# A change to a kernel

A Trainium2 kernel in raw Bass. Each change is traced through the code before it is run; then its result is given, and at the end why.

## The inputs

From the reference program:

~~~python
kernel_name = 'mk_macaron_d1_jaxref_r4_9efb2f'
~~~

The reference program's inputs, by name, type and shape:

~~~text
L0_attn_x: float32 [4, 512, 1024]
L0_attn_wq_a: float32 [384, 1024]
L0_attn_q_norm_w: float32 [384]
L0_attn_wq_b: float32 [6144, 384]
L0_attn_wkv_a: float32 [192, 1024]
L0_attn_kv_norm_w: float32 [128]
L0_attn_wkv_b: float32 [8192, 128]
L0_attn_wo: float32 [1024, 4096]
L0_ffn_router_w: float32 [8, 1024]
L0_ffn_router_b: float32 [8]
L0_ffn_A: float32 [8, 16, 1024]
L0_ffn_Bm: float32 [8, 1024, 16]
~~~

## The kernel

This version passes the check below. Parts that the changes do not touch are left out, as marked.

~~~python
from contextlib import ExitStack
import concourse.bass as bass
from concourse import mybir
ALU = mybir.AluOpType
ACT = mybir.ActivationFunctionType
F32 = mybir.dt.float32
F32R = mybir.dt.float32r
AX_X = mybir.AxisListType.X
P = 128
MASKED = -1.0e30
LN_EPS = 1e-5
RMS_EPS = 1e-6
def build_macaron(nc, x, wzkv, qnorm, kvnorm, wqn, wpe, wk, wv, wo, ra, rb, bm,
                  c_ident, c_mask, c_tri, c_tok, c_pos, kept_out, kept_q, out):
    TOK, D = x.shape
    SEQ = c_pos.shape[2]
    NPAIR = TOK // SEQ // 2
    NT = 2 * SEQ // P
    HT = NT // 2
    PAIR = 2 * SEQ
    KD = D // P
    NH, _, QL = wqn.shape
    KQ = QL // P
    L = wk.shape[2]
    RO = c_tok.shape[2]
    ZK = QL + L + RO
    NG = NH // 2
    E = rb.shape[0]
    R = (ra.shape[1] - E) // E
    ER = E * R
    RA = E + ER
    NS = SEQ // P
    HALF = 512
# ... lines 34 to 45 left out
    F0 = [0, NT, 3 * NT]
    NF = [NT, 2 * NT, NT]
# ... lines 48 to 63 left out
    with ExitStack() as ctx:
        def sb(name, shape, dt=F32):
            return ctx.enter_context(nc.sbuf_tensor(name, shape, dt))
        def sem(name):
            return ctx.enter_context(nc.semaphore(name))
        xacc = sb("xacc", [P, NT, D])
# ... lines 70 to 72 left out
        lat = sb("lat", [P, 2, NT, L], F32R)
# ... lines 74 to 78 left out
        qn_bc = sb("qn_bc", [P, QL])
        kvn_bc = sb("kvn_bc", [P, L])
        rb_bc = sb("rb_bc", [P, E])
        neg_half = sb("neg_half", [P, 2])
        def views(name, size, dt):
            buf = sb(name, [P, size], dt)
            def cut(start, *dims):
                n = 1
                for d in dims:
                    n *= d
                assert start + n <= size
                ap = buf[:, start:start + n]
                names = "abcd"[:len(dims)]
                if len(dims) > 1:
                    ap = ap.rearrange(f"p ({' '.join(names)}) -> p {' '.join(names)}",
                                      **{c: d for c, d in zip(names, dims)})
                return ap
            return cut
        W0 = 2 * KD * ZK
        W1 = W0 + 2 * KD * RA
        W2 = W1 + 2 * D
# ... lines 100 to 106 stand in the diff
        w_out = arena(0, 2, 2, D)
        pT = arena(4 * D, 2, NS, SEQ)
        w_pe = arena(W0, 2, QL)
        rope_r = arena(W0 + 2 * QL, 2, SEQ)
        w_q = arena(W0 + 2 * QL + 2 * SEQ, 2, 2, QL)
        A0 = W0 + 2 * QL + 2 * SEQ + 4 * QL
        assert A0 + 2 * SEQ == X0
        qT = [arena(A0, 2, PAIR), arena(X0 + 2 * PAIR, 2, PAIR)]
        qst = [arena(X0 + PAIR, PAIR), arena(8 * D, PAIR)]
        oT = arena(X0 + 4 * PAIR, 2, 2, 2, SEQ // 2)
        assert 8 * D + 2 * SEQ == W0
# ... lines 118 to 124 stand in the diff
        xn = [stage(S1, D), stage(S2, D)]
        hb = stage(S1 + D, NT, RA)
        s_bm = stage(S2 + D, D)
        zr = stage(S2 + D, ZK)
# ... lines 129 to 134 stand in the diff
        assert 3 * QL + 2 * L <= S0
        rope_f = stage(S0, 3, SEQ)
        prob = [stage(S1, poff(0, NS)), stage(S1 + poff(0, NS), poff(1, NS))]
        s_wv = stage(S2, 2, L)
        s_wo = stage(S2 + 2 * L, 2, D)
        xpre = sb("xpre", [P, D])
        assert NB * ZK <= S1 - D and 2 * SEQ == D
        stats = sb("stats", [P, 2, 2, 6])
        mom = sb("mom", [P, NT, 4])
        mom_pre = sb("mom_pre", [P, NT, 4])
        lgt = sb("lgt", [P, 3, NT, E])
        rank = sb("rank", [P, NT, E])
        gsc = sb("gsc", [P, 3, NT])
        cmp = sb("cmp", [P, 2, HT, E, E])
        hw = sb("hw", [P, HT, ER])
        ssq = sb("ssq", [P, 2, 2])
        rms = sb("rms", [P, 2])
        rtmp = sb("rtmp", [P, 2, RO])
        negmax = sb("negmax", [P, 2, NS])
        rowsum = sb("rowsum", [P, 2, NS])
        rrec = sb("rrec", [P, 2, NS])
        def pre(t):
            return [xpre[:, :], pos_tab[:, :, :].rearrange("p a n -> p (a n)"), stage(S1 - D, D)][t]
        def x_of(s, i):
            src = source(s, i)
            return pre(src[1]) if isinstance(src, tuple) else xacc[:, src, :]
        ps = ctx.enter_context(nc.psum_tensor("ps", [P, 8, HALF], F32))
        ZH = ZK // 2
# ... lines 163 to 169 stand in the diff
        def bout(f):
            return ps[:, 3:5, :] if f >= F0[2] + 2 and f % 2 == 0 else ps[:, 5:7, :]
        bhw = ps[:, 7, :]
        bt = ps[:, 7, :]
        def by_head(ap):
            return ap.rearrange("p (t h s) -> p h t s", h=2, s=HQ)
        def by_tile(ap):
            return ap.rearrange("p (t s) -> p t s", s=HQ)
        def bank_s(i):
            return ps[:, i % 2, :]
        def bank_t(i):
            return ps[:, 2 + i % 2, :]
        bank_pv = ps[:, 4, :]
        bank_q = ps[:, 5, :]
        def bank_y(j):
            return ps[:, 6 + j % 2, :]
        def bank_m(name, first):
            return bank_y({"m1": 0, "m3": 1}[name]) if first and name in ("m1", "m3") else bank_q
        ident_in = sem("ident_in")
        gate_in = sem("gate_in")
        consts_in = sem("consts_in")
        vec_const = sem("vec_const")
        half_ready = sem("half_ready")
        settled = sem("settled")
        ra_in = sem("ra_in")
        bm_in = sem("bm_in")
        wl_in = [sem(f"wl_in{n}") for n in range(NB)]
        wl_hi = sem("wl_hi")
# ... lines 198 to 203 stand in the diff
        bm_hi = sem("bm_hi")
        bm_lo = sem("bm_lo")
        x_in = [sem(f"x_in{j}") for j in range(NT)]
        ln_chain = sem("ln_chain")
        xm_in = sem("xm_in")
        pre_chain = sem("pre_chain")
        ln_rstd = sem("ln_rstd")
        xn_ready = sem("xn_ready")
        xt_done = sem("xt_done")
        xt_hi = sem("xt_hi")
        xt_lo = sem("xt_lo")
        h_done = sem("h_done")
        gate_chain = sem("gate_chain")
        gate_exp = sem("gate_exp")
        hw_ready = sem("hw_ready")
        hwt_done = sem("hwt_done")
        hwt_hi = sem("hwt_hi")
        hwt_lo = sem("hwt_lo")
        ffn_done = sem("ffn_done")
        ffn_added = sem("ffn_added")
# ... lines 224 to 269 left out
        def lat_at(s, i):
# ... lines 271 to 274 left out
            return [s * KD + k for k in at.get(i, ())]
# ... lines 276 to 309 left out
        def q_events(p, last, first=False):
# ... lines 311 to 365 left out
        def out_weights_back(eng, g, half):
            s = slice(half * HALF, (half + 1) * HALF)
# ... lines 368 to 371 left out
        def _(sp):
            def load_ra():
                sp.dma_start(s_ra, ra.rearrange("(k p) n -> p k n", p=P)).then_inc(ra_in, 16)
# ... lines 375 to 379 left out
            def load_lat(n):
                used = n - NB + 1 if n % KD >= NB else n // KD * KD
# ... lines 382 to 384 left out
                buf = n % KD % NB
                sp.dma_start(s_lat[:, buf, :], wzkv_k[:, n % KD, :]).then_inc(wl_in[buf], 16)
# ... lines 387 to 514 left out
            def attention(p):
                sp.wait_ge(wl_hi, (p + 1) * KD)
                sp.wait_ge(wl_lo, (p + 1) * KD)
# ... lines 518 to 528 left out
            def store(s, i):
                sp.wait_ge(ffn_added, F0[s] + i + 1)
# ... lines 531 to 546 left out
            sp.wait_ge(ra_hi, 1)
            sp.wait_ge(ra_lo, 1)
# ... lines 549 to 552 left out
            for h in range(2):
                own = slice(HQ * h, HQ * h + HQ)
# ... lines 555 to 557 left out
            for n in range(NB, KD):
# ... lines 559 to 564 left out
            load_lat(KD)
            load_lat(KD + 1)
            sp.wait_ge(ra_hi, 2)
            sp.wait_ge(ra_lo, 2)
            load_x(1, NT + 2)
            load_lat(KD + 2)
            for t in range(NT):
# ... lines 572 to 575 left out
                if t in (0, 1, 2, 4, 5):
                    load_lat(KD + {0: 3, 1: 4, 2: 5, 4: 6, 5: 7}[t])
# ... lines 578 to 587 left out
            sp.wait_ge(ffn_added, F0[2] + NT)
            sp.dma_start(outt[2 * NT - 1, :, HALF:D], xacc[:, target(2, NT - 1), HALF:D]).then_inc(stored[NT - 1], 16)
# ... lines 590 to 593 left out
        def _(pe):
            def products(dst, passes, start=True, stop=True, skip=False):
                for n, (w, m) in enumerate(passes):
                    last = nc.tensor.matmul(dst, w, m, start=start and n == 0,
                                            stop=stop and n == len(passes) - 1, skip_group_check=skip)
                return last
            def three(w_hi, w_lo, m_hi_, m_lo_):
                return [(w_hi, m_hi_), (w_hi, m_lo_), (w_lo, m_hi_)]
            def turn_x(u, left):
                pe.wait_ge(xn_ready, u + 1)
                if left:
                    pe.wait_ge(xt_hi, left)
                    pe.wait_ge(xt_lo, left)
                for k in range(KD):
                    last = nc.tensor.transpose(bx(u)[:, k * P:(k + 1) * P], xn[u % 2][:, k * P:(k + 1) * P], ident[:, :])
                last.then_inc(xt_done, 1)
            def ffn_up(f, u, k0=0, k1=KD):
                if k0 == 0:
                    pe.wait_ge(xt_hi, u + 1)
                    pe.wait_ge(xt_lo, u + 1)
                    if f:
# ... lines 615 to 623 stand in the diff
                pe.wait_ge(hw_ready, c + 1)
                if c:
                    pe.wait_ge(hwt_hi, c)
                    pe.wait_ge(hwt_lo, c)
                for t in range(HT):
                    last = nc.tensor.transpose(bhw[:, t * P:(t + 1) * P], hw[:, t, :], ident[:, :])
                last.then_inc(hwt_done, 1)
            def ffn_down(f):
                if f % HT == 0:
                    pe.wait_ge(hwt_hi, f // HT + 1)
                    pe.wait_ge(hwt_lo, f // HT + 1)
                before = f - 1 if f >= F0[2] + 3 else 0 if f == F0[2] + 2 else f
                if before:
                    pe.wait_ge(ffn_added, before)
                t = f % HT
                hT = [hwT[:, part, t * P:(t + 1) * P] for part in range(2)]
                for n in range(2):
                    s = slice(n * HALF, (n + 1) * HALF)
                    last = products(bout(f)[:, n, :], three(hT[0], hT[1], w_bm[:, 0, s], w_bm[:, 1, s]))
                    if f == F0[2] + NF[2] - 1 and n == 0:
                        last.then_inc(half_done, 1)
                last.then_inc(ffn_done, 1)
            def latents(n, u, k0, k1):
# ... lines 647 to 652 left out
                for k in range(k0, k1):
                    for c, (xp, wp) in enumerate(((0, 0), (0, 1), (1, 0))):
                        for half in range(2):
                            last = nc.tensor.matmul(bzs[half], xnT[:, b, xp, k * P:(k + 1) * P],
                                                    w_lat[:, wp, k, half * ZH:(half + 1) * ZH],
                                                    start=(k == 0 and c == 0), stop=(k == KD - 1 and c == 2))
                if k1 == KD:
# ... lines 660 to 668 left out
            def ffn_step(s, i):
                f, u = F0[s] + i, U0[s] + i
                if s == 0 and i == NF[0] - 1:
                    ffn_up(f, u, 0, 4)
                    ffn_down(f - 6)
                    ffn_up(f, u, 4, KD)
                    ffn_down(f - 5)
                    turn_x(u + 1, u)
                    ffn_down(f - 4)
                    return
                if s and i >= 6 and i % HT == 2:
                    ffn_up(f, u, 0, 6)
                    ffn_down(f - 6)
                    ffn_up(f, u, 6, KD)
                else:
                    ffn_up(f, u)
                if i + 2 < NF[s]:
                    turn_ffn(s, i + 2)
                if i >= 5 and i % HT == 1:
                    if s and i == 5:
                        pe.wait_ge(y_added, all_y(s - 1))
                    turn_h(f // HT - 1)
                if i == 5:
                    pe.wait_ge(bm_hi, s + 1)
                    pe.wait_ge(bm_lo, s + 1)
                    return
                if s == 0:
                    if i == 6:
                        ffn_down(f - 6)
                elif i % HT != 1:
                    ffn_down(f - 5)
                if i == NF[s] - 1 and LAT[s]:
                    turn_x(u + 1, u)
                if i == NF[s] - 1:
                    ffn_down(f - 4)
            def turn_ffn(s, i):
                turn_x(U0[s] + i, U0[s] + i - 1 if i > 1 else 0)
            def rest_of_ffn(s, j):
                if j == 0:
                    turn_h((F0[s] + NF[s]) // HT - 1)
                else:
                    ffn_down(F0[s] + NF[s] - 5 + j)
            def lat_step(s, j):
                p = lat_pair(s)
                n, u = p * NT + j, U0[s] + NF[s] + j
                if j == 0:
                    pe.wait_ge(wl_hi, (p + 1) * KD)
                    pe.wait_ge(wl_lo, (p + 1) * KD)
                    pe.wait_ge(h_read, F0[s] + NF[s])
# ... lines 718 to 721 left out
                if j == NT - 3:
                    pe.wait_ge(lat_hi, 4 * (p * NT + HT))
                    pe.wait_ge(lat_lo, 4 * (p * NT + HT))
                    pe.wait_ge(ffn_added, F0[s] + NF[s])
# ... lines 726 to 728 left out
                latents(n, u, 6, KD)
# ... lines 730 to 733 left out
                if j == 1:
                    pe.wait_ge(hwt_hi, (F0[s] + NF[s]) // HT)
                    pe.wait_ge(hwt_lo, (F0[s] + NF[s]) // HT)
                if j:
                    turn_latents(n - 1)
            def first_body(s):
# ... lines 740 to 761 left out
                latents(n, u, 6, KD)
# ... lines 763 to 830 left out
            def fill(p, g, name, ev):
# ... lines 832 to 836 left out
                if name[0] == "q":
# ... lines 838 to 841 left out
                    s = slice(b * SEQ, (b + 1) * SEQ)
                    passes = []
                    for c in range(KQ):
                        cs = slice(c * P, (c + 1) * P)
                        passes += three(w_q[:, h, 0, cs], w_q[:, h, 1, cs], zT[:, 0, c, s], zT[:, 1, c, s])
                    products(bank_q, passes).then_inc(q_full, 1)
                elif name[0] == "p":
# ... lines 849 to 853 left out
                    s = slice(b * SEQ + c0, b * SEQ + c1)
                    passes = []
                    for c in range(KQ):
                        cs = slice(c * P, (c + 1) * P)
                        passes += three(w_pe[:, 0, cs], w_pe[:, 1, cs], zT[:, 0, c, s], zT[:, 1, c, s])
                    products(bank_q[:, c0:c1], passes).then_inc(q_full, 1)
# ... lines 860 to 872 left out
            def scores(p, g, k, i, first, last):
# ... lines 874 to 887 left out
                qs = slice((4 * u + i) * P, (4 * u + i + 1) * P)
                ks = slice(b * SEQ, b * SEQ + keys_of(u, i))
                dst = bank_s(i)[:, 0:keys_of(u, i)]
                products(dst, three(qT[b][:, 0, qs], qT[b][:, 1, qs], keyT[:, 0, ks], keyT[:, 1, ks])
                         + [(qst[b][:, qs], ropeT[:, 0, ks]), (qst[b][:, qs], ropeT[:, 1, ks])])\
# ... lines 893 to 903 left out
            def values(n, k, first):
# ... lines 905 to 911 left out
                for j in range(count):
                    t = b * NS + j
                    s = slice(max(0, 2 * j - 4 * u) * P, SEQ)
                    last = products(bank_pv[:, s], three(lat[:, 0, t, :], lat[:, 1, t, :], pT[:, 0, j, s], pT[:, 1, j, s]),
                                    start=(j == 0), stop=(j == count - 1))
                last.then_inc(pv_done, 1)
            def output(p, g, k, j, first, last):
# ... lines 919 to 932 left out
                ts = slice(j % 2 * P, (j % 2 + 1) * P)
                hs = slice(half * HALF, (half + 1) * HALF)
                passes = []
                for h in range(2):
                    passes += three(oT[:, k % 2, 0, h, ts], oT[:, k % 2, 1, h, ts], w_out[:, h, 0, hs], w_out[:, h, 1, hs])
                products(bank_y(j), passes).then_inc(y_done, 1)
# ... lines 939 to 967 left out
            def drained(p, s):
# ... lines 969 to 971 left out
                def up(i):
                    ffn_up(F0[s] + i, U0[s] + i)
# ... lines 974 to 989 left out
                pe.wait_ge(ra_hi, s + 1)
                pe.wait_ge(ra_lo, s + 1)
# ... lines 992 to 1017 left out
            pe.wait_ge(ra_hi, 1)
            pe.wait_ge(ra_lo, 1)
            for i in range(NF[0]):
                ffn_step(0, i)
            lat_steps(0)
            attention(0)
            for i in range(5, NF[1]):
                ffn_step(1, i)
            lat_steps(1)
            attention(1)
            for i in range(5, NF[2]):
                ffn_step(2, i)
            pe.wait_ge(hwt_lo, (F0[2] + NF[2]) // HT - 1)
            pe.wait_ge(h_read, F0[2] + NF[2])
            keep_clock(12, bt)
            rest_of_ffn(2, 0)
            keep_clock(8, ps[:, 2, :])
            for j in range(1, 5):
                rest_of_ffn(2, j)
        @block.scalar
        def _(act):
            def hi(dst, src):
# ... lines 1040 to 1046 stand in the diff
            def normalise(u, src, m):
                act.wait_ge(ln_rstd, u + 1)
                if u > 1:
                    act.wait_ge(xt_done, u - 1)
                nc.scalar.activation(xn[u % 2], src, ACT.Identity, bias=m[:, 3:4], scale=m[:, 2:3]).then_inc(xn_ready, 1)
            def norm_ffn(s, i):
                if taken_early(s, i) and i > NT:
                    act.wait_ge(x_in[i - NT], 32)
                normalise(U0[s] + i, x_of(s, i), mom_of(s, i))
            def norm_lat(s, j):
                normalise(U0[s] + NF[s] + j, xacc[:, slot_of(lat_pair(s), j), :], mom[:, j])
            def turned_x(u):
                act.wait_ge(xt_done, u + 1)
                hi(xnT[:, u % 2, 0, :], bx(u)).then_inc(xt_hi, 1)
            def turned_ffn(s, i):
                if i >= 2:
                    act.wait_ge(h_done, F0[s] + i - 1)
                turned_x(U0[s] + i)
            def turned_lat(s, j):
                if j >= 2:
                    act.wait_ge(zk_done, lat_pair(s) * NT + j - 1)
                else:
                    act.wait_ge(h_done, F0[s] + NF[s] + j - 1)
# ... lines 1070 to 1078 stand in the diff
                act.wait_ge(wl_in[buf], 16 * (before + 1))
                hi(w_lat[:, 0, n % KD, :], s_lat[:, buf, :]).then_inc(wl_hi, 1)
            def gates(c):
                act.wait_ge(gate_chain, c * GATE_STEPS + 3)
                ts = slice((c % 2) * HT, (c % 2 + 1) * HT)
                nc.scalar.activation(lgt[:, 1, ts], lgt[:, 0, ts], ACT.Exp).then_inc(gate_exp, 1)
            def turned_h(c):
                act.wait_ge(hwt_done, c + 1)
                if c:
                    act.wait_ge(ffn_done, HT * c)
                hi(hwT[:, 0, :], bhw).then_inc(hwt_hi, 1)
            def keep_latents(n):
                act.wait_ge(zk_done, n + 1)
                if n:
                    act.wait_ge(zck_ready, n)
                for half in range(2):
                    hi(zr[:, half * ZH:(half + 1) * ZH], bzs[half]).then_inc(z_read, 1)
            def squares(n):
# ... lines 1097 to 1102 stand in the diff
                nc.scalar.activation(junk[:, 0:L], zr[:, QL:QL + L], ACT.Square, scale=float(L ** -0.5),
                                     accum_out=ssq[:, 0, 1:2]).then_inc(ssq_ready, 1)
            def latents(n):
                t = n % NT
                act.wait_ge(zckt_done, n + 1)
                ts = slice(t * P, (t + 1) * P)
                hi(lat[:, 0, t, :], zck[:, QL:QL + L]).then_inc(lat_hi, 1)
                hi(zT[:, 0, :, ts], bt[:, 0:QL].rearrange("p (k t) -> p k t", k=KQ)).then_inc(lat_hi, 1)
                hi(keyT[:, 0, ts], bt[:, QL:QL + P]).then_inc(lat_hi, 1)
                hi(ropeT[:, 0, ts], bkk(n)).then_inc(lat_hi, 1)
            def ffn_step(s, i):
                c = (F0[s] + i) // HT
                if s == 1 and i == NF[s] - 1:
                    norm_lat(s, 0)
                keep_h(F0[s] + i)
                if i + 2 < NF[s]:
                    turned_ffn(s, i + 2)
                if i >= 5 and i % HT == 1:
                    turned_h(c - 1)
                if s == 0 and i == NF[s] - 1:
                    norm_lat(s, 0)
                if i % HT == 3:
                    gates(c)
                if LAT[s] and i == NF[s] - 1:
                    turned_lat(s, 0)
                if i == 0:
                    split_bm(s)
                if i + 3 < NF[s]:
                    norm_ffn(s, i + 3)
                if LAT[s] and i == NF[s] - 1:
                    norm_lat(s, 1)
                if s == 1 and i == 5:
                    act.wait_ge(y_done, all_y(0))
                for n in lat_at(s, i):
                    lat_weights(n)
            def lat_step(s, j):
# ... lines 1139 to 1143 left out
                if j == 1:
                    turned_h((F0[s] + NF[s]) // HT - 1)
# ... lines 1146 to 1237 left out
            def read_fill(p, g, name, ev, first=False):
# ... lines 1239 to 1259 left out
                hi(dst, src).then_inc(q_act, 1)
# ... lines 1261 to 1268 left out
            def turned(n, k, i):
                count = blocks_of(k % 2, i)
                act.wait_ge(pt_done, 4 * n + i + 1)
                hi(pT[:, 0, 0:count, i * P:(i + 1) * P],
                   bank_t(i)[:, 0:count * P].rearrange("p (j s) -> p j s", s=P)).then_inc(pt_hi, 1)
            def valued(n, k):
                act.wait_ge(pv_done, n + 1)
                hi(oT[:, k % 2, 0].rearrange("p h (t s) -> p h t s", s=HQ), by_head(bank_pv)).then_inc(o_hi, 1)
            def split_wpe(p, g):
                act.wait_ge(wpe_in, 16 * (p * NG + g + 1))
                hi(w_pe[:, 0, :], s_wpe.rearrange("p k n -> p (k n)")).then_inc(wpe_hi, 1)
# ... lines 1280 to 1311 left out
            def drained(p, s):
# ... lines 1313 to 1323 left out
                for i in range(5):
                    keep_h(F0[s] + i)
                    turned_ffn(s, i + 2)
                    if i == 3:
                        gates((F0[s] + i) // HT)
# ... lines 1329 to 1339 left out
                    lat_step(s, j)
            split_ra(0)
            norm_ffn(0, 0)
            turned_ffn(0, 0)
            norm_ffn(0, 1)
            norm_ffn(0, 2)
            turned_ffn(0, 1)
            for i in range(NF[0]):
                ffn_step(0, i)
            lat_steps(0)
            attention(0)
            for i in range(5, NF[1]):
                ffn_step(1, i)
            lat_steps(1)
            attention(1)
            for i in range(5, NF[2]):
                ffn_step(2, i)
            turned_h((F0[2] + NF[2]) // HT - 1)
        @block.vector
        def _(dve):
            def lo(dst, src, part):
# ... lines 1361 to 1367 stand in the diff
                    nc.vector.bn_stats(st[:, half, :], xs[:, half * HALF:(half + 1) * HALF]).then_inc(chain, 1)
                dve.wait_ge(chain, 3 * n + 2)
                nc.vector.bn_aggr(m[:, 0:2], st).then_inc(chain, 1)
            def mom_ffn(s, i):
                if s == 0:
                    dve.wait_ge(x_in[i], 16)
                else:
                    dve.wait_ge(y_added, y_final(s - 1, i))
                moments(chain_n(U0[s] + i), x_of(s, i), mom[:, i], ln_chain)
            def mom_early(g, k):
                n, t = early_tile(g, k)
                dve.wait_ge(xm_in, 16 * (n + 1))
                moments(n, xpre[:, :], mom_pre[:, t], pre_chain)
            def mom_lat(s, j):
                dve.wait_ge(ffn_added, F0[s] + NF[s] - NT + j + 1)
                moments(chain_n(U0[s] + NF[s] + j), xacc[:, slot_of(lat_pair(s), j), :], mom[:, j], ln_chain)
            def turned_x(u):
                dve.wait_ge(xt_hi, u + 1)
                lo(xnT[:, u % 2, 1, :], bx(u), xnT[:, u % 2, 0, :]).then_inc(xt_lo, 1)
            def gates(c, stage_):
                first = (0, 3, 8, GATE_STEPS)
                step = [first[stage_]]
                base = c * GATE_STEPS
                def link(ins):
                    step[0] += 1
                    ins.then_inc(gate_chain, 1)
                    dve.wait_ge(gate_chain, base + step[0])
                V = nc.vector
                ts = slice((c % 2) * HT, (c % 2 + 1) * HT)
                logit, ex, gate = (lgt[:, i, ts] for i in range(3))
                top, total, scale = (gsc[:, i, ts] for i in range(3))
# ... lines 1399 to 1405 stand in the diff
                    link(V.tensor_reduce(top, logit, AX_X, ALU.max))
                    link(V.tensor_tensor(logit, logit, per_tile(top), ALU.subtract))
                if stage_ == 1:
                    dve.wait_ge(gate_exp, c + 1)
                    mine = ex.rearrange("p t (e a) -> p t e a", a=1).to_broadcast([P, HT, E, E])
                    other = ex.rearrange("p t (a e) -> p t a e", a=1).to_broadcast([P, HT, E, E])
                    before = tri[:, :, :].rearrange("p (a e) f -> p a e f", a=1).to_broadcast([P, HT, E, E])
                    link(V.tensor_tensor(cmp[:, 0], other, mine, ALU.is_gt))
                    link(V.tensor_tensor(cmp[:, 1], other, mine, ALU.is_equal))
                    link(V.tensor_tensor(cmp[:, 1], cmp[:, 1], before, ALU.mult))
                    link(V.tensor_tensor(cmp[:, 0], cmp[:, 0], cmp[:, 1], ALU.add))
                    link(V.tensor_reduce(rank[:, ts], cmp[:, 0], AX_X, ALU.add))
                if stage_ == 2:
                    link(V.scalar_tensor_tensor(gate, rank[:, ts], 1.5, ex, ALU.is_lt, ALU.mult))
                    link(V.tensor_reduce(total, gate, AX_X, ALU.add))
                    link(V.reciprocal(scale, total))
                    link(V.tensor_scalar(scale, scale, FFN_SCALE, None, ALU.mult))
                    link(V.tensor_tensor(gate, gate, per_tile(scale), ALU.mult))
                    if c:
                        dve.wait_ge(hwt_done, c)
                    w = gate.rearrange("p t (e a) -> p t e a", a=1).to_broadcast([P, HT, E, R])
                    V.tensor_tensor(hw[:, :].rearrange("p t (e r) -> p t e r", r=R),
                                    hb[:, ts, E:RA].rearrange("p t (e r) -> p t e r", r=R), w,
                                    ALU.mult).then_inc(hw_ready, 1)
                assert step[0] == first[stage_ + 1]
            def turned_h(c):
                dve.wait_ge(hwt_hi, c + 1)
                lo(hwT[:, 1, :], bhw, hwT[:, 0, :]).then_inc(hwt_lo, 1)
            def ffn_add(s, i):
                if s == 2 and i == NF[s] - 1:
                    dve.wait_ge(half_done, 1)
                    xs = xacc[:, target(s, i), 0:HALF]
                    nc.vector.tensor_tensor(xs, bout(F0[s] + i)[:, 0], xs, ALU.add).then_inc(half_added, 1)
                dve.wait_ge(ffn_done, F0[s] + i + 1)
# ... lines 1440 to 1443 left out
                if s == 2 and i == NF[s] - 1:
                    nc.vector.tensor_tensor(dst[:, 1], bout(F0[s] + i)[:, 1], xs[:, 1], ALU.add).then_inc(ffn_added, 1)
                    return
                nc.vector.tensor_tensor(dst, bout(F0[s] + i), xs, ALU.add).then_inc(ffn_added, 1)
            def tokens(n):
# ... lines 1449 to 1454 left out
                k0 = QL + L
# ... lines 1456 to 1463 left out
                V.scalar_tensor_tensor(zck[:, QL:QL + L], zr[:, QL:QL + L], rms[:, 1:2], kvn_bc[:, :],
# ... lines 1465 to 1467 left out
                V.tensor_tensor(zck[:, QL + L:ZK + RO].rearrange("p (a w) -> p a w", a=2),
                                twice[0], twice[1], ALU.add).then_inc(zck_ready, 1)
            def latents(n):
                t = n % NT
                ts = slice(t * P, (t + 1) * P)
                dve.wait_ge(lat_hi, 4 * n + 1)
                lo(lat[:, 1, t, :], zck[:, QL:QL + L], lat[:, 0, t, :]).then_inc(lat_lo, 1)
                dve.wait_ge(lat_hi, 4 * n + 3)
                lo(zT[:, 1, :, ts], bt[:, 0:QL].rearrange("p (k t) -> p k t", k=KQ), zT[:, 0, :, ts]).then_inc(lat_lo, 1)
                lo(keyT[:, 1, ts], bt[:, QL:QL + P], keyT[:, 0, ts]).then_inc(lat_lo, 1)
                dve.wait_ge(lat_hi, 4 * n + 4)
                lo(ropeT[:, 1, ts], bkk(n), ropeT[:, 0, ts]).then_inc(lat_lo, 1)
            def ffn_step(s, i):
                c = (F0[s] + i) // HT
                last = i == NF[s] - 1
                turning = i >= 5 and i % HT == 1
                if turning:
                    turned_h(c - 1)
                    if i + 2 < NF[s]:
                        turned_x(U0[s] + i + 2)
                for n in mom_at(s, i):
                    mom_ffn(s, n)
                if i >= HT and i % HT == 0:
                    gates(c - 1, 1)
                    gates(c - 1, 2)
                if s == 0 and i == 2:
                    dve.wait_ge(gate_in, 32)
                if i >= 6 and i % HT == 2 or s == 0 and last:
                    ffn_add(s, i - 6)
                    for j in first_lats(s, i):
                        mom_lat(s, j)
                if i % HT == 3:
                    gates(c, 0)
                if i + 2 < NF[s] and not turning:
                    turned_x(U0[s] + i + 2)
                if i >= 6 and not turning and not (s == 2 and last) and not (s == 0 and i == 6):
                    ffn_add(s, i - 5)
                if s == 1 and i == NF[1] - 2:
                    mom_lat(s, 1)
                if LAT[s] and last:
                    turned_x(U0[s] + NF[s])
                    if s == 1:
                        mom_lat(s, 2)
                    ffn_add(s, i - 4)
                    if s == 0:
                        mom_lat(s, 2)
            def lat_step(s, j):
                p = lat_pair(s)
                n = p * NT + j
                c = (F0[s] + NF[s]) // HT - 1
# ... lines 1518 to 1634 left out
            def read_fill(p, g, name, ev):
# ... lines 1636 to 1639 left out
                if name[0] == "q":
                    b, h = int(name[1]) // 2, int(name[1]) % 2
                    high, low = (by_head(qT[b][:, part, :])[:, h] for part in range(2))
                    lo(low, by_tile(bank_q), high).then_inc(q_dve, 1)
                elif name[0] == "m":
                    h, s = int(name[1]) % 2, slice(int(name[1]) // 2 * HALF, (int(name[1]) // 2 + 1) * HALF)
                    lo(w_out[:, h, 1, s], bank_m(name, ev is FIRST_EV[p]), w_out[:, h, 0, s]).then_inc(q_dve, 1)
                else:
                    h = int(name[1])
                    lo(w_q[:, h, 1, :], bank_q[:, 0:QL], w_q[:, h, 0, :]).then_inc(q_dve, 1)
            def maxima(p, g, k, i):
# ... lines 1651 to 1655 left out
                nc.vector.tensor_tensor(diagonal, diagonal, masks, ALU.add).then_inc(masked, 1)
# ... lines 1657 to 1667 left out
            def pt_split(n, k, i):
# ... lines 1669 to 1671 left out
                lo(ap[1], bank_t(i)[:, 0:count * P].rearrange("p (j s) -> p j s", s=P), ap[0]).then_inc(pt_lo, 1)
            def y_add(p, g, k, j):
# ... lines 1674 to 1676 left out
                nc.vector.tensor_tensor(xs, bank_y(j), xs, ALU.add).then_inc(y_added, 1)
            def o_split(n, k):
                dve.wait_ge(o_hi, n + 1)
                high, low = (oT[:, k % 2, part].rearrange("p h (t s) -> p h t s", s=HQ) for part in range(2))
                lo(low, by_head(bank_pv), high).then_inc(o_lo, 1)
# ... lines 1682 to 1713 left out
            def drained(p, s):
# ... lines 1715 to 1746 left out
                gates(F0[s] // HT, 0)
                turned_x(u + 5)
                gates(F0[s] // HT, 1)
                gates(F0[s] // HT, 2)
# ... lines 1751 to 1769 left out
            for i in range(NF[0]):
                ffn_step(0, i)
            lat_steps(0)
            attention(0)
            for i in range(5, NF[1]):
                ffn_step(1, i)
            lat_steps(1)
            attention(1)
            for i in range(5, NF[2]):
                ffn_step(2, i)
            c = (F0[2] + NF[2]) // HT - 1
# ... lines 1781 to 1787 left out
        def _(pool):
            G = nc.gpsimd
            def ln(u, moms, chain, count):
                def m(a):
                    return moms[:, a:a + 1]
                pool.wait_ge(chain, count)
                G.tensor_scalar_add(m(1), m(1), LN_EPS).then_inc(pool_chain, 1)
                pool.wait_ge(pool_chain, 3 * u + 1)
                G.tensor_tensor(m(2), m(1), neg_half[:, 0:1], ALU.pow).then_inc(pool_chain, 1)
                pool.wait_ge(pool_chain, 3 * u + 2)
                G.tensor_tensor(m(3), m(0), m(2), ALU.mult).then_inc(pool_chain, 1)
                pool.wait_ge(pool_chain, 3 * u + 3)
                G.tensor_scalar(m(3), m(3), -1.0, None, ALU.mult).then_inc(ln_rstd, 1)
            def ln_ffn(s, i):
                u = U0[s] + i
                if taken_early(s, i):
                    ln(u, mom_of(s, i), pre_chain, 3 * NT)
                else:
                    ln(u, mom_of(s, i), ln_chain, 3 * chain_n(u) + 3)
            def ln_lat(s, j):
                u = U0[s] + NF[s] + j
                ln(u, mom[:, j], ln_chain, 3 * chain_n(u) + 3)
            def lat_weights(n):
                pool.wait_ge(wl_hi, n + 1)
                G.tensor_tensor(w_lat[:, 1, n % KD, :], s_lat[:, n % KD % NB, :], w_lat[:, 0, n % KD, :].bitcast(F32),
                                ALU.subtract).then_inc(wl_lo, 1)
# ... lines 1814 to 1819 stand in the diff
                pool.wait_ge(rms_chain, n + 1)
                if n:
# ... lines 1822 to 1827 stand in the diff
                    ln_ffn(s, i + 4)
                if s == 1 and i == NF[1] - 1:
                    for j in range(3):
                        ln_lat(s, j)
                if i == 0:
                    split_bm(s)
                for n in lat_at(s, i):
                    if s == 0 and n == KD - 1:
                        ln_lat(0, 0)
                    lat_weights(n)
                if s == 0 and i == NF[0] - 1:
                    ln_lat(0, 1)
                    ln_lat(0, 2)
            def lat_step(s, j):
                p = lat_pair(s)
                n = p * NT + j
                if j:
                    rms_norm(n - 1)
                if j == 2:
                    split_wpe(p, 0)
                if j < 5:
                    ln_lat(s, j + 3)
            def split_wpe(p, g):
                pool.wait_ge(wpe_hi, p * NG + g + 1)
                settle(pool)
                G.tensor_tensor(w_pe[:, 1, :], s_wpe.rearrange("p k n -> p (k n)"), w_pe[:, 0, :].bitcast(F32),
                                ALU.subtract).then_inc(wpe_lo, 1)
            def rotate(r, a_wait, first=False, between=None, c0=0, c1=SEQ):
# ... lines 1856 to 1868 left out
                link(G.tensor_tensor(both, raw, pos_tab[:, 0, c0:c1], ALU.mult))
# ... lines 1870 to 1873 left out
                link(G.tensor_tensor(swapped, swapped, pos_tab[:, 1, c0:c1], ALU.mult))
                link(G.tensor_tensor(high, both, swapped, ALU.add))
                link(G.tensor_tensor(both, both, swapped, ALU.add))
                G.tensor_tensor(low, both, high.bitcast(F32), ALU.subtract).then_inc(rope_ready, 1)
# ... lines 1878 to 1886 left out
                if not last:
                    rotate(turns(p, g, 1) + 1 + first, qbase(p, g) + ev["pe0"][0] + 1)
            def attention(p):
                body(p, 0, first=True)
                with pool.Fori(1, NG - 1) as g:
                    body(p, g)
                body(p, NG - 1, last=True)
            def lat_steps(s):
                p = lat_pair(s)
                for j in range(NT - 1):
                    if j == NT - 2:
                        pool.wait_ge(consts_in, 16 * (8 + p))
                        rotate(turns(p, 0, 0), qbase(p, 0) + PRO[p]["pe0"][0] + 1, first=True,
                               between=lambda: lat_step(s, NT - 2))
                    else:
                        lat_step(s, j)
                rms_norm(p * NT + NT - 2)
                rms_norm(p * NT + NT - 1)
                rotate(turns(p, 0, 1), qbase(p, 0) + PRO[p]["pe1"][0] + 1, c1=PART)
            def drained(s):
                for i in range(NT):
# ... lines 1908 to 1913 stand in the diff
            pool.wait_ge(half_ready, 1)
            for i in range(4):
                ln_ffn(0, i)
            for i in range(NF[0]):
                ffn_step(0, i)
            lat_steps(0)
            attention(0)
            drained(1)
            for i in range(5, NF[1]):
                ffn_step(1, i)
# ... lines 1924 to 1929 stand in the diff
    import concourse.bacc as bacc
    from concourse import mybir as mb
    from concourse.bass_utils import run_bass_kernel_spmd
    B, S, D = np.shape(L0_attn_x)
    QL = np.shape(L0_attn_wq_a)[0]
    L = np.shape(L0_attn_kv_norm_w)[0]
    RO = np.shape(L0_attn_wkv_a)[0] - L
    NOPE = 128
    NH = np.shape(L0_attn_wq_b)[0] // (NOPE + RO)
    E, R, _ = np.shape(L0_ffn_A)
    pairs = np.r_[0:RO:2, 1:RO:2]
    wkv_a = np.asarray(L0_attn_wkv_a)
    wkv_a = np.concatenate([wkv_a[:L], wkv_a[L:][pairs]])
    wq_b = np.asarray(L0_attn_wq_b).reshape(NH, NOPE + RO, QL)
    rot = wq_b[:, NOPE:][:, pairs].reshape(NH // 2, 2 * RO, QL)
    wkv_b = np.asarray(L0_attn_wkv_b).reshape(NH, 2 * NOPE, L)
    freq = (1.0 / np.float32(10000.0) ** (np.arange(0, RO, 2, dtype=np.float32) / np.float32(RO))).astype(np.float32)
    ang = np.outer(np.arange(S, dtype=np.float32), freq).astype(np.float32)
    cos, sin = np.cos(ang), np.sin(ang)
    tok = np.stack([np.concatenate([cos, cos], 1), np.concatenate([-sin, sin], 1)], 1)
    pos = np.stack([np.concatenate([cos, cos, cos, cos], 1), np.concatenate([-sin, sin, -sin, sin], 1)], 0)
    row = np.arange(128)
    arrays = {
        "x": np.asarray(L0_attn_x).reshape(B * S, D),
# ... lines 1954 to 1960 left out
        "wo": np.asarray(L0_attn_wo).T.reshape(NH, NOPE, D),
        "ra": np.concatenate([np.asarray(L0_ffn_router_w), np.asarray(L0_ffn_A).reshape(E * R, D)]).T,
        "rb": np.asarray(L0_ffn_router_b),
        "bm": np.asarray(L0_ffn_Bm).transpose(0, 2, 1).reshape(E * R, D),
# ... lines 1965 to 1977 left out
    out = nc.dram_tensor("out_0", (B * S, D), mb.dt.float32, kind="ExternalOutput").ap()
    kept_out = nc.dram_tensor("kept_out", (NH // 2, 128, 2, 2, D), mb.dt.float32, kind="Internal").ap()
# ... lines 1980 to 1982 left out
    return r.results[0]["out_0"].reshape(B, S, D)
~~~

## The check

Each version is built for the chip and then run in the instruction-level simulator with its race detector on. The run must end, and the outputs must be finite and agree with the reference within bounds. A version can fail by a data race, a semaphore race, a deadlock, NaN or inf, wrong values, a read of memory that it has not written, or a refusal by the build. The simulator fills memory that was never written with NaN and refuses most reads of bytes that still belong to an earlier tile. The race detector takes semaphore waits and drains, with what follows from them, as order. Queue order serves between TensorE's matmuls and transposes, except in the row-tile case below; on another engine it does not order a compute instruction's write after an earlier compute instruction's read, whatever the distance. It also counts as data races, when nothing orders them, two engines on one PSUM bank and 32-partition quadrant, reads included; two matmuls from different row tiles of one tiling mode into one bank and quadrant; and two Pool instructions in which different Q7 cores both read or both write the same 16 partitions, the cores being counted from each operand's start partition. A wait on an engine's compute instruction covers its earlier compute instructions. Most reads of SBUF or PSUM bytes last written under another tensor's name are refused, padding included.

## Change 1, to the kernel above

~~~diff
--- before.py
+++ after.py
@@ -100,7 +100,7 @@
         X0 = W2 + P
         arena = views("arena", X0 + 4 * D + 2 * HALF + 2 * SEQ, F32R)
         w_lat = arena(0, 2, KD, ZK)
-        w_ra = arena(W0, 2, KD, RA)
+        w_ra = arena(W0, KD, 2, RA)
         w_bm = arena(W1, 2, D)
         xnT = arena(X0, 2, 2, KD * P)
         hwT = arena(X0 + 4 * D, 2, HT * P)
@@ -118,7 +118,7 @@
         S0 = 2 * ZK + 2 * L
         S1 = S0 + 3 * SEQ
         S2 = S1 + poff(0, NS) + poff(1, NS)
-        stage = views("stage", S2 + 2 * L + 2 * D, F32)
+        stage = views("stage", S2 + 2 * RA + 2 * D, F32)
         NB = 3
         s_lat = stage(0, NB, ZK)
         s_ra = stage(S0, KD, RA)
@@ -129,6 +129,8 @@
         zck = stage(S2 + D + ZK, ZK + RO)
         junk = stage(S1 + D + NT * RA, QL)
         assert S1 + D + NT * RA + QL <= S2
+        h_parts = [stage(S2 + 2 * D, 2 * RA), junk[:, 0:2 * RA]]
+        assert L <= RA
         s_wpe = stage(0, KQ, P)
         s_wqn = stage(QL, 2, QL)
         s_wk = stage(3 * QL, 2, L)
@@ -163,7 +165,7 @@
         def bx(u):
             even = u % 2 == 0 or any(U0[s] + NF[s] <= u < U0[s] + NF[s] + NT for s in range(3) if LAT[s])
             return (ps[:, 0:2, :] if even else ps[:, 3:5, :]).rearrange("p a b -> p (a b)")
-        bh = ps[:, 2, 0:RA]
+        bh = ps[:, 2, 0:2 * RA]
         def bkk(n):
             return ps[:, 2 if n % NT < 5 else 6, 0:P]
         bzs = [ps[:, 3 + n, 0:ZH] for n in range(2)]
@@ -198,6 +200,7 @@
         wl_lo = sem("wl_lo")
         pool_chain = sem("pool_chain")
         h_read = sem("h_read")
+        h_added = sem("h_added")
         z_read = sem("z_read")
         ra_hi = sem("ra_hi")
         ra_lo = sem("ra_lo")
@@ -615,9 +618,11 @@
                         pe.wait_ge(h_read, f)
                 b = u % 2
                 for k in range(k0, k1):
-                    passes = three(xnT[:, b, 0, k * P:(k + 1) * P], xnT[:, b, 1, k * P:(k + 1) * P],
-                                   w_ra[:, 0, k, :], w_ra[:, 1, k, :])
-                    last = products(bh, passes, start=(k == 0), stop=(k == KD - 1))
+                    ks = slice(k * P, (k + 1) * P)
+                    nc.tensor.matmul(bh, xnT[:, b, 0, ks], w_ra[:, k].rearrange("p a r -> p (a r)"),
+                                     start=(k == 0), stop=False, skip_group_check=True)
+                    last = nc.tensor.matmul(bh[:, 0:RA], xnT[:, b, 1, ks], w_ra[:, k, 0, :],
+                                            start=False, stop=(k == KD - 1), skip_group_check=True)
                 if k1 == KD:
                     last.then_inc(h_done, 1)
             def turn_h(c):
@@ -1040,7 +1045,7 @@
                 return nc.scalar.activation(dst, src, ACT.Copy)
             def split_ra(n):
                 act.wait_ge(ra_in, 16 * (n + 1))
-                hi(w_ra[:, 0], s_ra).then_inc(ra_hi, 1)
+                hi(w_ra[:, :, 0, :], s_ra).then_inc(ra_hi, 1)
             def split_bm(n):
                 act.wait_ge(bm_in, 16 * (n + 1))
                 hi(w_bm[:, 0], s_bm).then_inc(bm_hi, 1)
@@ -1070,9 +1075,9 @@
                 turned_x(U0[s] + NF[s] + j)
             def keep_h(f):
                 act.wait_ge(h_done, f + 1)
-                if f >= NT:
-                    act.wait_ge(hw_ready, f // HT - 1)
-                hi(hb[:, f % NT, :], bh).then_inc(h_read, 1)
+                if f >= 2:
+                    act.wait_ge(h_added, f - 1)
+                hi(h_parts[f % 2], bh).then_inc(h_read, 1)
             def lat_weights(n):
                 buf = n % KD % NB
                 before = len(range(buf, KD, NB)) * (n // KD) + n % KD // NB
@@ -1097,6 +1102,8 @@
                 if n:
                     act.wait_ge(rms_ready, n)
                 act.wait_ge(z_read, 2 * n + 2)
+                if n % NT == 0:
+                    act.wait_ge(h_added, F0[n // NT] + NF[n // NT])
                 nc.scalar.activation(junk[:, 0:QL], zr[:, 0:QL], ACT.Square, scale=float(QL ** -0.5),
                                      accum_out=ssq[:, 0, 0:1]).then_inc(ssq_ready, 1)
                 act.wait_ge(ssq_ready, 2 * n + 1)
@@ -1361,7 +1368,7 @@
                 return nc.vector.tensor_tensor(dst, src, part.bitcast(F32), ALU.subtract)
             def split_ra(n):
                 dve.wait_ge(ra_hi, n + 1)
-                lo(w_ra[:, 1], s_ra, w_ra[:, 0]).then_inc(ra_lo, 1)
+                lo(w_ra[:, :, 1, :], s_ra, w_ra[:, :, 0, :]).then_inc(ra_lo, 1)
             def moments(n, xs, m, chain):
                 st = stats[:, n % 2]
                 for half in range(2):
@@ -1399,7 +1406,7 @@
                 def per_tile(ap):
                     return ap.rearrange("p (t a) -> p t a", a=1).to_broadcast([P, HT, E])
                 if stage_ == 0:
-                    dve.wait_ge(h_read, (c + 1) * HT)
+                    dve.wait_ge(h_added, (c + 1) * HT)
                     link(V.tensor_tensor(logit, hb[:, ts, 0:E],
                                          rb_bc[:, :].rearrange("p (a e) -> p a e", a=1).to_broadcast([P, HT, E]),
                                          ALU.add))
@@ -1814,6 +1821,12 @@
             def split_bm(n):
                 pool.wait_ge(bm_hi, n + 1)
                 G.tensor_tensor(w_bm[:, 1], s_bm, w_bm[:, 0].bitcast(F32), ALU.subtract).then_inc(bm_lo, 1)
+            def add_h(f):
+                pool.wait_ge(h_read, f + 1)
+                if f >= NT:
+                    pool.wait_ge(hw_ready, f // HT - 1)
+                G.tensor_tensor(hb[:, f % NT, :], h_parts[f % 2][:, 0:RA], h_parts[f % 2][:, RA:2 * RA],
+                                ALU.add).then_inc(h_added, 1)
             def rms_norm(n):
                 pool.wait_ge(ssq_ready, 2 * n + 2)
                 G.tensor_scalar_add(ssq[:, 1, :], ssq[:, 0, :], RMS_EPS).then_inc(rms_chain, 1)
@@ -1822,6 +1835,7 @@
                     pool.wait_ge(zck_ready, n)
                 G.tensor_tensor(rms[:, :], ssq[:, 1, :], neg_half[:, :], ALU.pow).then_inc(rms_ready, 1)
             def ffn_step(s, i):
+                add_h(F0[s] + i)
                 for n in mom_at(s, i):
                     ln_ffn(s, n)
                 if taken_early(s, i + 4) and i + 4 < NF[s]:
@@ -1908,6 +1922,8 @@
                     ln_ffn(s, i)
                     if i == 3:
                         split_bm(s)
+                    if i >= 3:
+                        add_h(F0[s] + i - 3)
                 if s == 1:
                     ln_ffn(s, NT)
             G.memset(neg_half[:, :], -0.5).then_inc(half_ready, 1)
@@ -1924,6 +1940,8 @@
             lat_steps(1)
             attention(1)
             drained(2)
+            for i in range(5, NF[2]):
+                ffn_step(2, i)
 def kernel(L0_attn_x, L0_attn_wq_a, L0_attn_q_norm_w, L0_attn_wq_b, L0_attn_wkv_a, L0_attn_kv_norm_w,
            L0_attn_wkv_b, L0_attn_wo, L0_ffn_router_w, L0_ffn_router_b, L0_ffn_A, L0_ffn_Bm):
     import numpy as np
~~~

### Trace

1. The hunks in order.
- `w_ra` becomes `arena(W0, KD, 2, RA)`, with the same size and the parts now adjacent per k.
- `stage` ends at S2 + 2·RA + 2·D instead of S2 + 2·L + 2·D.
- New `h_parts`: one slice at S2 + 2D, one on `junk`.
- `bh` widens to `ps[:, 2, 0:2 * RA]` in bank 2.
- New semaphore `h_added`.
- `ffn_up`: two matmuls per k, one over 2·RA columns and one over the first RA.
- ACT `split_ra` and DVE `split_ra` follow the new layout.
- `keep_h` copies both halves to `h_parts[f % 2]` and waits on `h_added` instead of `hw_ready`.
- `squares` waits on `h_added` at n % NT == 0.
- DVE `gates` stage 0 waits on `h_added`.
- Pool gains `add_h`, called at the head of `ffn_step` and inside `drained`.
- Pool gains the loop `for i in range(5, NF[2])`.

2. Sizes. `assert 8 * D + 2 * SEQ == W0` and `2 * SEQ == D`, with D = 2·HALF = 1024, give SEQ = 512, KD = 8, NT = 8, HT = 4 and ZK = 576. `A0 + 2 * SEQ == X0` requires 6·QL + 4·SEQ = 16·RA + 2·D + P. QL = 384, L = 128 and RO = 64 then give RA = 136. So `bh` is 272 fp32 columns, inside one bank of 512. `stage` grows by 16 words, or 64 bytes. The SBUF total cannot be formed because several allocations are left out.

3. Does the accumulation hold? At k = 0 the first matmul has `start=True` over 272 columns, and the second adds over 0:136. For k = 1 to 7 both add. Columns 0:136 collect hi·hi plus lo·hi, and columns 136:272 collect hi·lo, so all three old products are present. The Trainium skill's PSUM page states that a matmul without `first_mm` adds where `has_written` is set, and these bits were set at k = 0. Only the narrow matmul carries `stop`; that page says `last_mm` has no observable effect, and it allows a synchronised read in mid-group. `last.then_inc(h_done, 1)` is on the last matmul, and matmuls complete in order. The sum is sound.

4. Are the split writes shaped alike? `w_ra[:, :, 0, :]` is [P, 8, 136], the same as `s_ra`; the low part matches too. `w_ra[:, k]` is contiguous over 272 elements, so the rearrange is legal.

5. Which bytes does `h_parts[0]` share? It spans S2+2048 to S2+2320. `zck` spans S2+1600 to S2+2240. `zck` columns from QL on are written after `rms`, which needs Pool's `rms_norm`, then `ssq_ready`, then `squares`. That last one holds `act.wait_ge(h_added, F0[n // NT] + NF[n // NT])`, 8 or 24, so the write follows Pool's last read. `s_wo` also overlaps it; its load lines are left out.

6. `h_parts[1]` lies on `junk`, S1+2112 to S1+2384. `squares` writes `junk` only after the same wait. Between tiles, `keep_h(f)` waits for `h_added` at f−1, which is `add_h(f-2)`, the last reader of that buffer. Both buffers alternate safely.

7. `hb`: Pool now overwrites slot f % 8. `pool.wait_ge(hw_ready, f // HT - 1)` is 1 at f = 8 and 2 at f = 12, which covers the DVE reads of tile f−8. GpSimd touches only SBUF here. `gates` waits on the Pool writes through `h_added`.

8. Waits in the first FFN. Pool runs `ln_ffn(0, 0..3)`, then `add_h(0)` waits `h_read` 1. ACT reaches `keep_h(0)` needing only `ln_rstd` 3. At i = 7 of s = 0, Pool's `add_h(7)` needs `h_read` 8. ACT runs `keep_h(7)` first and calls `norm_lat(0, 0)` after it, so Pool passes. No cycle for s = 0.

9. Drain, s = 1. Pool does `ln_ffn(1, 3)`, `split_bm`, `add_h(8)`, then `ln_ffn(1, 4)`, and so on to `add_h(12)`: five adds, matching the five `keep_h` calls of ACT's `drained`. DVE's `gates(2, 0)` needs `h_added` 12, hence moments 4 to 6 before it; the lines placing those are left out.

10. Middle trip, s = 1, i = 9: `add_h(17)` needs `h_read` 18 and `hw_ready` 3. ACT's `keep_h(17)` heads its step 9 and needs `h_added` 16, made in Pool step 8. This moves.

11. Last trip, s = 1, i = 15. Is the order the same as in step 8? ACT's `ffn_step` opens with `if s == 1 and i == NF[s] - 1:` and `norm_lat(s, 0)`, and only then `keep_h(F0[s] + i)`. `norm_lat(1, 0)` calls `normalise(u, ...)` with u = U0[1] + 16, whose first line is `act.wait_ge(ln_rstd, u + 1)`. The increment numbered u + 1 comes from `ln_lat(1, 0)`: `ln` waits `pool_chain` at 3·u + 1 and counts up in order, so exactly u increments precede it. Pool calls `ln_lat(1, 0)` only in `ffn_step(1, 15)`, under `if s == 1 and i == NF[1] - 1:`.

12. Pool's `ffn_step(1, 15)` now begins with `add_h(23)`, whose first line is `pool.wait_ge(h_read, 24)`. The 24th `h_read` comes from `keep_h(23)`, which on ACT stands behind `norm_lat(1, 0)`. Pool waits for ACT, and ACT waits for an `ln_rstd` that Pool issues after that wait. Before the change, nothing in Pool's step 15 ahead of `ln_lat` waited on `h_read`. Both queues block in program order, so the cycle closes on every schedule.

13. The new loop for s = 2 would call `add_h(29..31)`; `lat_at(2, i)` is already called by ACT, and i + 4 exceeds 7, so little else is added. It lies behind the blocked point.

14. Weighing. Data, PSUM and numerics close on printed lines. The unseen placement of the drain moments and the SBUF total stay open. The certain fault is the Pool and ACT cycle at tile 23 of the second FFN, so the forecast is that the run stops there without finishing.

Verdict before the run: it deadlocks (chance of passing: 4 in 100).

### Result

The version deadlocked.

~~~text
DeadlockException: Deadlock detected!
simulate(): machine quiescent with 8 timeline(s) still parked — deadlock:
  Core 0: PL waits for ACT, ACT waits for PL.
  The program has branches, so an instruction said to be still to come may never run.
  Core 0: PL is stuck at I-10717 (EventSemaphore, just before kernel.py:1828): h_read (Sem114) is 23 and must be >= 24. ACT I-7027 (Activation, kernel.py:1045) would add 1, but comes 3 instructions after I-7023, where ACT is stuck; 8 more instructions would add to it.
  Core 0: ACT is stuck at I-7023 (EventSemaphore, just before kernel.py:1056): ln_rstd (Sem132) is 32 and must be >= 33. PL I-10726 (TensorScalarPtr, kernel.py:1807) would add 1, but comes 5 instructions after I-10717, where PL is stuck; 15 more instructions would add to it.
  Core 0: DVE is stuck at I-9122 (TensorTensor, kernel.py:1410): h_added (Sem115) is 23 and must be >= 24. PL I-10718 (TensorTensor, kernel.py:1828) would add 1, but comes 1 instruction after I-10717, where PL is stuck; 8 more instructions would add to it.
  Core 0: PE is stuck at I-3748 (EventSemaphore, just before kernel.py:611): xn_ready (Sem133) is 32 and must be >= 33. ACT I-7024 (Activation, kernel.py:1056) would add 1, but comes 1 instruction after I-7023, where ACT is stuck; 15 more instructions would add to it.
  Core 0: SP is stuck at I-498 (DMACopy, kernel.py:502): q_act (Sem186) is 193 and must be >= 194. ACT I-7144 (Activation, kernel.py:1045) would add 1, but comes 82 instructions after I-7023, where ACT is stuck; 18
~~~

## Trying a fix

Step 12 found it: PL waits `h_read` 24 in `add_h(23)`, ACT waits `ln_rstd` 33. `add_h(23)` must follow `ln_lat(1, 0)`, yet precede `ln_lat(1, 2)`, whose moments DVE issues behind `gates(5, 0)`, parked on `h_added` 24. Pool's step 15 alone needs the move.

~~~diff
--- before.py
+++ after.py
@@ -1836,5 +1836,6 @@
                 G.tensor_tensor(rms[:, :], ssq[:, 1, :], neg_half[:, :], ALU.pow).then_inc(rms_ready, 1)
             def ffn_step(s, i):
-                add_h(F0[s] + i)
+                if not (s == 1 and i == NF[1] - 1):
+                    add_h(F0[s] + i)
                 for n in mom_at(s, i):
                     ln_ffn(s, n)
@@ -1844,4 +1845,6 @@
                     for j in range(3):
                         ln_lat(s, j)
+                        if j == 0:
+                            add_h(F0[s] + i)
                 if i == 0:
                     split_bm(s)
~~~

`ln_lat(1, 0)` gives ACT its 33rd `ln_rstd`, so `keep_h(23)` runs and `add_h(23)` frees DVE's `gates(5, 0)` before `ln_lat(1, 2)` needs its moments. Every count is unchanged. The open risks lie past the old stop: the third FFN's drain, the new Pool loop with the unseen `mom_at` and `lat_at`, and the staging space shared with `zck` and `s_wo`. The earlier tiles ran the same pattern, so a pass is likely. Chance of passing: 82 in 100.

The patched version passed the check.

The run confirms that the moved `add_h(23)` ends the wait cycle and that the later steps, the third FFN included, pass; the patched version was not run on a chip. The patch cures the fault and keeps the whole change. Pool's `ln_lat(1, 1)` still comes behind the wait for `h_read` 24, as it did in change 1; only `ln_lat(1, 0)` moved ahead of it. ACT could be mended instead, with `keep_h` ahead of `norm_lat(s, 0)`, untested. The forecast left `mom_at` and `lat_at` open, since their lines are left out.

## Why change 1 failed

The deciding rule comes from the code's wait order: each queue blocks in program order, so a wait placed ahead of the increment that its own partner needs first can never be met, on any schedule. Before the change, Pool's step 15 had no `h_read` wait in front of `ln_lat(1, 0)`, and that protected ACT's early `norm_lat(s, 0)`. The Trainium skill's page on hangs lists an unsatisfiable set of semaphore waits as a hang on hardware, so a chip would hang too (not run).

The trace in hindsight. The trace's forecast was right. Steps 11 and 12 decided it, and both hold.

Step 10 is false in "made in Pool step 8": `keep_h(17)` needs `h_added` 16, which `add_h(15)` supplies in Pool step 7. Nothing rests on it.

Step 2 took QL, L and RO without naming the printed lines that fix them, though they satisfy the asserts. Step 9 left the drain's moments open, and steps 2 and 5 left the SBUF total and the `s_wo` loads open. The failing run built and got past the s = 1 drain, and the patched version shows that the check accepts the rest. The runs showed no second fault.

To carry over. When a new producer-consumer handshake is put at the head of one engine's loop step, compare both engines' instruction order in every special-cased trip: a wait placed ahead of an increment that the partner needs before it can answer closes a cycle.
